# A change to a kernel

A Trainium2 kernel in raw Bass. Each change is traced through the code before it is run; then its result is given, and at the end why.

## The inputs

From the reference program:

~~~python
kernel_name = 'mk_decoder_preln_d2_seqx_r8_105e98'
~~~

The reference program's inputs, by name, type and shape:

~~~text
x: float32 [16, 128, 256]
ctx_1024: float32 [16, 128, 128]
mask_BxS2_bf1: bool [16, 128]
L0_attn_Wqkv: float32 [768, 256]
L0_attn_Wout: float32 [256, 256]
L0_xattn_Wq: float32 [256, 2048]
L0_xattn_Wk: float32 [128, 2048]
L0_xattn_Wv: float32 [128, 2048]
L0_xattn_Wo: float32 [2048, 256]
L0_xattn_gq: float32 [128]
L0_xattn_gk: float32 [128]
L0_ffn_router_weight: float32 [8, 256]
L0_ffn_sh_gate: float32 [1024, 256]
L0_ffn_sh_up: float32 [1024, 256]
L0_ffn_sh_down: float32 [256, 1024]
L0_ffn_r_gate: float32 [128, 256]
L0_ffn_r_up: float32 [128, 256]
L0_ffn_r_down: float32 [256, 128]
L1_attn_Wq: float32 [256, 256]
L1_attn_bq: float32 [256]
L1_attn_Wk: float32 [256, 64]
L1_attn_bk: float32 [64]
L1_attn_Wv: float32 [256, 64]
L1_attn_bv: float32 [64]
L1_attn_Wo: float32 [256, 256]
L1_attn_bo: float32 [256]
L1_xattn_Wq: float32 [256, 2048]
L1_xattn_Wk: float32 [128, 1024]
L1_xattn_Wv: float32 [128, 1024]
L1_xattn_Wo: float32 [2048, 256]
L1_ffn_gate_w: float32 [1024, 256]
L1_ffn_up_w: float32 [1024, 256]
L1_ffn_down_w: float32 [256, 1024]
~~~

## The kernel

This version passes the check below. Parts that the changes do not touch are left out, as marked.

~~~python
import numpy as np
import concourse.bass as bass
from concourse import mybir
from contextlib import ExitStack
F32 = mybir.dt.float32
BF16 = mybir.dt.bfloat16
F32R = mybir.dt.float32r
I32 = mybir.dt.int32
HIGH_BITS = -(1 << 12)
ALU = mybir.AluOpType
ACT = mybir.ActivationFunctionType
AX = mybir.AxisListType
P = 128
BATCHES = 16
PARTS = ((0, 0), (0, 1), (1, 0))
EMBED = 256
EC = EMBED // P
LN_EPS = 1e-5
NEG = -1e30
def nonneg(count):
    return max(count, 0) if isinstance(count, int) else count
class Chain:
    def __init__(self, engine, sem, per):
        self.engine, self.sem, self.per = engine, sem, per
    def start(self, batch):
        self.base, self.done = batch * self.per, 0
    def __call__(self, instruction):
        self.done += 1
        assert self.done <= self.per
        instruction.then_inc(self.sem, 1)
        self.engine.wait_ge(self.sem, self.base + self.done)
def pipeline(engine, step):
    step(0, 0, True, False, False)
    step(1, 1, True, True, False)
    step(2, 0, True, True, True)
    step(3, 1, True, True, True)
    with engine.Fori(4, BATCHES - 1, 2) as t:
        step(t, 0, True, True, True)
        step(t + 1, 1, True, True, True)
    step(BATCHES, 0, False, True, True)
    step(BATCHES + 1, 1, False, False, True)
SEMAPHORES = 50
class Core:
    def __init__(self, nc, ctx):
        self.nc, self.ctx = nc, ctx
        self.x = ctx.enter_context(nc.sbuf_tensor("x", [P, BATCHES * EMBED], F32))
        self.mean = ctx.enter_context(nc.sbuf_tensor("mean", [P, BATCHES], F32))
        self.variance = ctx.enter_context(nc.sbuf_tensor("variance", [P, BATCHES], F32))
        self.rstd = ctx.enter_context(nc.sbuf_tensor("rstd", [P, BATCHES], F32))
        self.minus_half = ctx.enter_context(nc.sbuf_tensor("minus_half", [P, BATCHES], F32))
        self.ident = ctx.enter_context(nc.sbuf_tensor("ident", [P, P], F32))
        self.ident_bf = ctx.enter_context(nc.sbuf_tensor("ident_bf", [P, P], BF16))
# ... lines 53 to 60 stand in the diff
        self.x_loaded = [ctx.enter_context(nc.semaphore(f"x_loaded_{c}")) for c in range(4)]
        self.weights_loaded = [ctx.enter_context(nc.semaphore(f"weights_loaded_{n}")) for n in range(6)]
    def batch_x(self, b):
        return self.x[:, bass.ds(b * EMBED, EMBED)]
    def column(self, tensor, b):
        return tensor[:, bass.ds(b, 1)]
class Layer:
    def __init__(self, core, n, name, ctx):
        self.parity, self.used = n % 2, 0
        self.core, self.nc, self.name, self.ctx = core, core.nc, name, ctx
        self.h = self.sbuf("h", [P, EMBED], F32)
        self.hT = self.sbuf("hT", [P, EC, P], F32)
        self.new_x = self.sbuf("new_x", [P, EMBED], F32)
        self.stats = self.sbuf("stats", [P, 6], F32)
        self.mean_var = self.sbuf("mean_var", [P, 2], F32)
        self.h_ready = self.sem("h_ready")
        self.hT_filled = self.sem("hT_filled")
        self.hT_ready = self.sem("hT_ready")
        self.y_filled = self.sem("y_filled")
        self.x_updated = self.sem("x_updated")
        self.tail_chain = self.sem("tail_chain")
    def sbuf(self, name, shape, dtype=F32):
        return self.ctx.enter_context(self.nc.sbuf_tensor(f"{self.name}_{name}", shape, dtype))
    def sem(self, name):
        self.used += 1
        return self.core.semaphores[self.parity][self.used - 1]
    def clear_last_layers_semaphores(self, sp):
        last = [s.num for s in self.core.semaphores[1 - self.parity]]
        assert last == list(range(last[0], last[0] + SEMAPHORES))
        sp.sem_clear(range(last[0], last[0] + SEMAPHORES))
    def pool_rstd(self, pool, b, steps):
        pool.wait_ge(self.tail_chain, steps * (b + 1))
        pool.tensor_tensor(self.core.column(self.core.rstd, b), self.core.column(self.core.variance, b),
                           self.core.minus_half[:, 0:1], ALU.pow)
    def dve_normalise(self, dve, b):
        dve.wait_ge(self.hT_filled, nonneg(b))
        dve.tensor_scalar(self.h[:, :], self.core.batch_x(b), self.core.column(self.core.mean, b),
                          self.core.column(self.core.rstd, b), ALU.subtract, ALU.mult)\
           .then_inc(self.h_ready, 1)
    def pe_transpose_h(self, pe, b, bank):
        pe.wait_ge(self.h_ready, b + 1)
        for c in range(EC):
            last = pe.transpose(bank[:, c * P:(c + 1) * P], self.h[:, c * P:(c + 1) * P],
                                self.core.ident[:, :])
        last.then_inc(self.hT_filled, 1)
    def act_copy_hT(self, act, b, bank):
        act.wait_ge(self.hT_filled, b + 1)
        act.activation(self.hT[:, :, :], bank[:, 0:EMBED].rearrange("p (c t) -> p c t", c=EC),
                       ACT.Copy).then_inc(self.hT_ready, 1)
    def dve_update_x(self, dve, b, y, chain, scale=None):
        dve.wait_ge(self.y_filled, b + 1)
# ... lines 112 to 116 left out
        update.then_inc(self.x_updated, 1)
        dve.wait_ge(self.x_updated, b + 1)
        self.dve_statistics(dve, b, chain)
    def dve_statistics(self, dve, b, chain):
        chain(dve.bn_stats(self.stats[:, :], self.new_x[:, :]))
        dve.tensor_scalar(self.core.batch_x(b), self.new_x[:, :], 1.0, None, ALU.mult)
        chain(dve.bn_aggr(self.mean_var[:, :], self.stats[:, :]))
        dve.tensor_scalar(self.core.column(self.core.mean, b), self.mean_var[:, 0:1], 1.0, None, ALU.mult)
        chain(dve.tensor_scalar(self.core.column(self.core.variance, b), self.mean_var[:, 1:2], LN_EPS,
                                None, ALU.add))
STATISTICS_STEPS = 3
def setup(nc, core, x_dram, ident_dram, weights):
    with ExitStack() as ctx:
        layer = Layer(core, 1, "setup", ctx)
# ... lines 131 to 134 left out
        PER = BATCHES // CHUNKS
# ... lines 136 to 140 left out
        def _(sp):
            for c in range(CHUNKS):
# ... lines 143 to 145 left out
                if c == 0:
                    sp.dma_start(core.ident[:, :], ident_dram).then_inc(ident_loaded, 16)
# ... lines 148 to 176 left out
def load_weights(sp, core, n, dram, parts=2):
# ... lines 178 to 183 left out
WEIGHT_PARTS = 2
SPLIT_COLUMNS = 6144
def batch_there(b):
    return not isinstance(b, int) or 0 <= b < BATCHES
def causal_attention(nc, core, dram, weights, next_weights, high_weights, low_weights):
    HEADS, D = 16, 16
    SLOTS = 4
    PER = HEADS // SLOTS
    SCALE = float(D) ** -0.5
    ROWS = 32
    TILE = 32
    HALF = D // 2
    n = 0
    with ExitStack() as ctx:
        layer = Layer(core, n, "causal", ctx)
        sem, sbuf = layer.sem, layer.sbuf
        region = core.region[n]
        at = 0
        def place(columns, pattern=None, **sizes):
            nonlocal at
            part = region[:, at:at + columns]
# ... lines 205 to 216 left out
        hT = [layer.hT, place(EC * P, "p (c t) -> p c t", c=EC)]
# ... lines 218 to 225 left out
        reciprocal = sbuf("reciprocal", [P, HEADS])
# ... lines 227 to 232 left out
        bank_h, bank_qk, bank_qkT = core.banks[5:8]
# ... lines 234 to 243 left out
        weights_high, weights_low, weights_split = sem("weights_high"), sem("weights_low"), sem("weights_split")
# ... lines 245 to 296 left out
            def step(t, s):
                if batch_there(t):
                    mask_maxima(t, s, 1)
                if batch_there(t + 1):
                    narrow_own_keys(t + 1, 1 - s)
                if batch_there(t):
                    split_weights(t, s)
                if batch_there(t + 1):
                    mask_maxima(t + 1, 1 - s, 0)
                if batch_there(t - 2):
                    layer.pool_rstd(pool, t - 2, STATISTICS_STEPS)
# ... lines 308 to 406 left out
            def update_x(b):
                dve.wait_ge(layer.y_filled, b + 1)
                dve.tensor_tensor(layer.new_x[:, :], core.batch_x(b), bank_qk[:, 0:EMBED], ALU.add)\
                   .then_inc(layer.x_updated, 1)
# ... lines 411 to 563 left out
        self.largest, self.scale, self.inverse = (layer.sbuf(f"{name}_{x}", [P, blocks])
                                                  for x in ("largest", "scale", "inverse"))
# ... lines 566 to 601 left out
def normed_cross_attention(nc, core, dram, next_weights, high_weights, low_weights):
    HEADS, D = 16, P
    GROUPS = 4
    PER = HEADS // GROUPS
# ... lines 606 to 608 left out
        layer = Layer(core, n, "cross1", ctx)
        sem, sbuf = layer.sem, layer.sbuf
        region = core.region[n % 2]
# ... lines 612 to 618 left out
        high = [sbuf(f"high{s}", [P, EC + 1, P], F32R) for s in range(2)]
        low = [sbuf(f"low{s}", [P, EC + 1, P], F32R) for s in range(2)]
        split_weights = (high_weights, low_weights)
# ... lines 622 to 624 left out
        maxima, shift, sums, reciprocal = small("maxima"), small("shift"), small("sums"), small("reciprocal")
# ... lines 626 to 628 left out
        bank_q, bank_k, bank_qT, bank_kT, bank_scores, bank_probsT, bank_out, bank_y = core.banks
# ... lines 630 to 632 left out
        high_ready, halves_ready = sem("high_ready"), sem("halves_ready")
# ... lines 634 to 688 left out
            def step(t, s):
                for g in range(GROUPS):
                    i = GROUPS * t + g
                    if there(i + 1):
                        rms_of_k(i + 1, (g + 1) % 2)
                    if there(i):
                        divide(i, g % 2)
                    if there(i + 1):
                        rms_of_q(i + 1, (g + 1) % 2)
                    if g == 2 and batch_there(t - 1):
                        layer.pool_rstd(pool, t - 1, STATISTICS_STEPS)
# ... lines 700 to 804 left out
            def update_x(b):
                dve.wait_ge(added, GROUPS * (b + 1))
                dve.tensor_tensor(layer.new_x[:, :], core.batch_x(b), bank_y[:, 0:EMBED], ALU.add)\
                   .then_inc(layer.x_updated, 1)
# ... lines 809 to 853 left out
            def turn_h(b, s):
                pe.wait_ge(layer.h_ready, b + 1)
                pe.wait_ge(context_loaded[s], loads(b, s))
                pe.wait_ge(kT_ready, nonneg(GROUPS * (b - 1) + 2))
                turn(bank_kT, [layer.h[:, 0:P], layer.h[:, P:2 * P], context[s][:, :]], layer.hT_filled)
# ... lines 859 to 938 left out
def masked_cross_attention(nc, core, dram, next_weights):
    HEADS, D = 16, P
# ... lines 941 to 943 left out
    PER = HEADS // GROUPS
    SCALE = float(D) ** -0.5
# ... lines 946 to 948 left out
    with ExitStack() as ctx:
        layer = Layer(core, n, "cross4", ctx)
        sem, sbuf = layer.sem, layer.sbuf
        region = core.region[n % 2]
        at = 0
        def weight(columns, pattern, **sizes):
            nonlocal at
            part = region[:, at:at + columns]
            at += columns
            return part.rearrange(pattern, **sizes)
# ... lines 959 to 968 left out
        hT = [layer.hT, sbuf("hT1", [P, EC, P])]
# ... lines 970 to 974 left out
        maxima, shift, sums, reciprocal = small("maxima"), small("shift"), small("sums"), small("reciprocal")
# ... lines 976 to 981 left out
        bank_q, bank_h, bank_scores = core.banks[0], core.banks[1], core.banks[2:4]
        bank_probsT, bank_out, bank_y = core.banks[4], core.banks[5], core.banks[6:8]
# ... lines 984 to 1032 left out
            def step(t, s):
                for g in range(GROUPS):
                    i = GROUPS * t + g
                    if there(i):
                        divide(i, g % 2)
                    if g == 0 and batch_there(t - 1):
                        round_slice(t - 1, 1 - s)
                    if g == 3 and batch_there(t - 1):
                        layer.pool_rstd(pool, t - 1, STATISTICS_STEPS)
            batches_in_turn(pool, step)
        @block.scalar
        def _(act):
# ... lines 1045 to 1058 left out
            def exponentials(i, x):
                act.wait_ge(shift_ready, i + 1)
                act.wait_ge(probsT_filled, nonneg(i - 1))
                for j in range(PER):
                    last = act.activation(probs[x][:, j, :], bank_scores[x][:, j * P:(j + 1) * P], ACT.Exp,
                                          scale=SCALE, bias=shift[x][:, j:j + 1])
# ... lines 1065 to 1088 left out
        def _(dve):
# ... lines 1090 to 1097 left out
            tail_step = Chain(dve, layer.tail_chain, STATISTICS_STEPS)
# ... lines 1099 to 1124 left out
            def update_x(b, s):
                dve.wait_ge(added, GROUPS * (b + 1))
                dve.tensor_tensor(layer.new_x[:, :], core.batch_x(b), bank_y[s][:, 0:EMBED], ALU.add)\
                   .then_inc(layer.x_updated, 1)
# ... lines 1129 to 1148 left out
        def _(pe):
            pe.wait_ge(core.weights_loaded[n], 16 * WEIGHT_PARTS)
            def fuse(k):
                if k >= 8:
                    pe.wait_ge(fused_ready[k % 2], (k - 8) // 2 + 1)
                bank = core.banks[k % 8]
# ... lines 1155 to 1174 left out
            def turn_h(b, s):
                pe.wait_ge(layer.h_ready, b + 1)
                pe.wait_ge(keys_loaded[s], loads(b, s))
                pe.wait_ge(layer.hT_ready, nonneg(b))
                turn(bank_h, [layer.h[:, 0:P], layer.h[:, P:2 * P], keys[s][:, :]], layer.hT_filled)
            def project_q(i, b, s, g):
                if g == 0:
                    pe.wait_ge(layer.hT_ready, b + 1)
# ... lines 1183 to 1209 left out
            def add_output(i, x, b, s, g):
                pe.wait_ge(headsT_ready, i + 1)
                if g == 0:
                    pe.wait_ge(layer.x_updated, nonneg(b - 1))
                for j in range(PER):
                    h = g * PER + j
                    last = pe.matmul(bank_y[s][:, 0:EMBED], headsT[x][:, j, :], wo[:, h, :],
                                     start=(h == 0), stop=(h == HEADS - 1))
                last.then_inc(added, 1)
            def step(t, s):
                for g in range(GROUPS):
# ... lines 1221 to 1228 left out
                    if g == 1 and batch_there(t + 1):
                        turn_h(t + 1, 1 - s)
                    if there(i + 1):
                        project_q(i + 1, b1, s1, g1)
                    if there(i - 1):
                        turn_probs(i - 1, g0 % 2)
                    if there(i - 2):
                        add_output(i - 2, g2 % 2, b2, s2, g2)
                    if there(i - 1):
                        weigh_context(i - 1, g0 % 2, b0, s0, g0)
# ... lines 1239 to 1394 stand in the diff
    GROUPS = 8
    PER = HEADS // GROUPS
    ROWS = PER * D
    SLOTS = P // ROWS
    SCALE = float(D) ** -0.5
    VW = 2 * D
    TILE = 2 * VW
    with ExitStack() as ctx:
        layer = Layer(core, n, "grouped", ctx)
        sem, sbuf = layer.sem, layer.sbuf
        region = core.region[n % 2]
        wq, wk, wo = (region[:, k * EC * EMBED:(k + 1) * EC * EMBED].rearrange("p (c n) -> p c n", c=EC)
                      for k in range(3))
        wv = region[:, 3 * EC * EMBED:3 * EC * EMBED + EC * GROUPS * D].rearrange("p (c n) -> p c n", c=EC)
# ... lines 1409 to 1422 left out
        reciprocal = sbuf("reciprocal", [P, HEADS])
# ... lines 1424 to 1436 left out
        def values_of(s, first, width):
            tiles = values[s].rearrange("p (i x) -> p i x", i=EC)[:, :, 0:P]
# ... lines 1439 to 1476 left out
            def step(t, s):
                if batch_there(t + 1):
                    narrow_q(t + 1, 1 - s)
                if batch_there(t - 2):
                    layer.pool_rstd(pool, t - 2, STATISTICS_STEPS)
                if batch_there(t + 2):
                    narrow_own_keys(t + 2, s)
# ... lines 1484 to 1557 left out
        def _(dve):
            heads_step = Chain(dve, heads_chain, 1)
            tail_step = Chain(dve, layer.tail_chain, STATISTICS_STEPS)
# ... lines 1561 to 1586 left out
            def update_x(b):
                dve.wait_ge(layer.y_filled, b + 1)
                dve.tensor_tensor(layer.new_x[:, :], core.batch_x(b), bank_misc[:, 0:EMBED], ALU.add)\
                   .then_inc(layer.x_updated, 1)
# ... lines 1591 to 1651 left out
            def project(wt):
                for m in range(EC):
                    for c in range(EC):
                        last = pe.matmul(bank_misc[:, m * P:(m + 1) * P], wt[:, c, m * P:(m + 1) * P],
                                         layer.hT[:, c, :], start=(c == 0), stop=(c == EC - 1))
                return last
# ... lines 1658 to 1675 left out
            def turn_h(b):
                pe.wait_ge(layer.h_ready, b + 1)
                for c in range(EC):
                    last = pe.transpose(bank_misc[:, c * P:(c + 1) * P], layer.h[:, c * P:(c + 1) * P],
                                        core.ident[:, :])
                last.then_inc(layer.hT_filled, 1)
# ... lines 1682 to 1732 left out
def mx_mlp(nc, core, dram, out):
    n = 5
    INTER = 1024
    TILES = INTER // P
    HALVES = INTER // 512
    GATE_UP_JOBS, WEIGHT_JOBS = 2 * EC * INTER // 512, 3 * EC * INTER // 512
    with ExitStack() as ctx:
        layer = Layer(core, n, "mx", ctx)
        sem, sbuf = layer.sem, layer.sbuf
        raw = core.region[n % 2]
        turned = core.region[1 - n % 2]
        w_gate = turned[:, 0:EC * INTER].rearrange("p (c n) -> p c n", c=EC)
        w_up = turned[:, EC * INTER:2 * EC * INTER].rearrange("p (c n) -> p c n", c=EC)
        w_down = turned[:, 2 * EC * INTER:3 * EC * INTER].rearrange("p (i n) -> p i n", i=TILES)
# ... lines 1747 to 1749 left out
        tanh = [sbuf(f"tanh{j}", [P, 512]) for j in range(HALVES)]
        gated = [sbuf(f"gated{j}", [P, 512]) for j in range(HALVES)]
        inner = [sbuf(f"inner{s}", [P, INTER]) for s in range(2)]
# ... lines 1753 to 1755 left out
        bank_h, bank_turn, bank_y = core.banks[0], core.banks[5:7], core.banks[7]
        bank_gate, bank_up = [core.banks[1], core.banks[3]], [core.banks[2], core.banks[4]]
# ... lines 1758 to 1761 left out
        half_filled, tanh_ready = sem("half_filled"), sem("tanh_ready")
        gated_ready, inner_ready = sem("gated_ready"), sem("inner_ready")
# ... lines 1764 to 1769 left out
            def step(t, s, front, middle, tail):
                if tail:
                    b = t - 2
                    sp.wait_ge(result_ready, b + 1)
                    sp.dma_start(out[bass.ds(b, 1), :, :].rearrange("b p e -> (b p) e"), result[s][:, :])\
                      .then_inc(stored[s], 16)
# ... lines 1776 to 1826 left out
        def _(dve):
            inner_step = Chain(dve, scale_chain, 5 * HALVES)
            h_step = Chain(dve, h_chain, 5)
            def step(t, s, front, middle, tail):
# ... lines 1831 to 1838 left out
                if middle:
                    b = t - 1
                    inner_step.start(b)
                    for j in range(HALVES):
# ... lines 1843 to 1846 left out
                        dve.scalar_tensor_tensor(gated[j][:, :], tanh[j][:, :], 1.0, bank_gate[j][:, :],
                                                 ALU.add, ALU.mult).then_inc(gated_ready, 1)
                        dve.wait_ge(gated_ready, i + 1)
                        dve.tensor_tensor(inner[1 - s][:, j * 512:(j + 1) * 512], gated[j][:, :], bank_up[j][:, :],
                                          ALU.mult).then_inc(inner_ready, 1)
                        dve.wait_ge(inner_rounded, nonneg(i - HALVES + 1))
                        dve.wait_ge(inner_ready, i + 1)
                        dve_scale(dve, inner[1 - s][:, j * 512:(j + 1) * 512], scratch[j], inner_step,
                                  2 * LEAST_SCALE, inner_scaled)
                if tail:
                    b = t - 2
                    dve.wait_ge(layer.y_filled, b + 1)
                    dve.wait_ge(stored[s], nonneg(16 * (b // 2) if isinstance(b, int) else (b - s) * 8))
                    dve.scalar_tensor_tensor(result[s][:, :], bank_y[:, 0:EMBED], 0.5, core.batch_x(b),
                                             ALU.mult, ALU.add).then_inc(result_ready, 1)
            pipeline(dve, step)
        @block.tensor
        def _(pe):
            def turn_weights(jobs):
                for k in jobs:
                    pe.wait_ge(weights_ready, nonneg(k - 1))
                    for i in range(4):
                        if k < GATE_UP_JOBS:
                            w, c, half = k // (2 * EC), k // 2 % EC, k % 2
                            at = w * EC * INTER + (4 * half + i) * EMBED + c * P
                        else:
                            tile, c = 2 * (k - GATE_UP_JOBS) + i // EC, i % EC
                            at = 2 * EC * INTER + c * INTER + tile * P
# ... lines 1875 to 1879 left out
            def step(t, s, front, middle, tail):
                def down(b, tiles):
                    for m in tiles:
                        if m % 4 == 0:
                            pe.wait_ge(innerT_ready, HALVES * b + m // 4 + 1)
                        last = pe.matmul(bank_y[:, 0:EMBED], innerT[:, m, :], w_down[:, m, :],
                                         start=(m == 0), stop=(m == TILES - 1))
                    return last
                for j in range(HALVES):
                    if middle:
                        b = t - 1
                        pe.wait_ge(layer.hT_ready, b + 1)
                        pe.wait_ge(inner_ready, nonneg(HALVES * (b - 1) + j + 1))
# ... lines 1893 to 1897 left out
                    if tail:
                        b = t - 2
                        pe.wait_ge(inner_rounded, HALVES * b + j + 1)
                        pe.wait_ge(innerT_ready, nonneg(HALVES * (b - 1) + j + 1))
# ... lines 1902 to 1912 left out
                if front:
                    pe.wait_ge(layer.hT_ready, nonneg(t))
# ... lines 1915 to 1917 left out
                    last.then_inc(layer.hT_filled, 1)
                if tail:
                    down(t - 2, range(TILES // 2, TILES)).then_inc(layer.y_filled, 1)
            pipeline(pe, step)
def evens_first(a):
    return a.reshape(*a.shape[:-1], -1, 8, 2).swapaxes(-1, -2).reshape(a.shape)
# ... lines 1924 to 1940 left out
def chunks(w):
    k, n = w.shape
    return w.reshape(k // P, P, n).transpose(1, 0, 2).reshape(P, -1)
def by_head(w):
    k, n = w.shape
    return w.reshape(k, n // P, P).transpose(2, 1, 0).reshape(P, -1)
def per_query_head(w):
    return np.repeat(w.reshape(*w.shape[:-1], 8, 1, 8), 4, axis=-2).reshape(*w.shape[:-1], -1)
def by_slot(w):
# ... lines 1950 to 1955 stand in the diff
    layers = [
# ... lines 1957 to 1965 stand in the diff
        [v["L1_ffn_gate_w"].reshape(-1, P, EMBED).transpose(1, 0, 2).reshape(P, -1),
         v["L1_ffn_up_w"].reshape(-1, P, EMBED).transpose(1, 0, 2).reshape(P, -1),
         v["L1_ffn_down_w"].reshape(EC, P, -1).transpose(1, 0, 2).reshape(P, -1)],
    ]
    return [np.concatenate(parts, axis=1) for parts in layers]
def build(nc, core_inputs, out):
    with ExitStack() as ctx:
        core = Core(nc, ctx)
# ... lines 1974 to 1986 stand in the diff
    values = {name: np.asarray(a) for name, a in inputs.items()}
    arrays = {"x": values["x"], "context": values["ctx_1024"], **constants()}
    arrays["gains"] = np.stack([values["L0_xattn_gq"], values["L0_xattn_gk"]], axis=1)
    head_of_row = (np.arange(P)[:, None] % 32 // 8 == np.arange(4)[None, :]).astype(np.float32)
    arrays["grouped_columns"] = np.concatenate(
        [values["L1_attn_bq"].reshape(EC, P).T, per_query_head(values["L1_attn_bk"]).reshape(EC, P).T, head_of_row],
        axis=1)
    arrays["grouped_rows"] = np.concatenate([values["L1_attn_bv"], values["L1_attn_bo"]])[None, :]
    arrays["mask"] = values["mask_BxS2_bf1"].T.view(np.uint8)
    for n, w in enumerate(packed_weights(values)):
# ... lines 1997 to 1999 left out
    drams = {name: nc.dram_tensor(f"in_{name}", a.shape, mybir.dt.from_np(a.dtype), kind="ExternalInput").ap()
             for name, a in arrays.items()}
    out = nc.dram_tensor("out", arrays["x"].shape, F32, kind="ExternalOutput").ap()
# ... lines 2003 to 2005 left out
~~~

## The check

Each version is built for the chip and then run in the instruction-level simulator with its race detector on. The run must end, and the outputs must be finite and agree with the reference within bounds. A version can fail by a data race, a semaphore race, a deadlock, NaN or inf, wrong values, a read of memory that it has not written, or a refusal by the build. The simulator fills memory that was never written with NaN and refuses most reads of bytes that still belong to an earlier tile. The race detector takes semaphore waits and drains, with what follows from them, as order. Queue order serves between TensorE's matmuls and transposes, except in the row-tile case below; on another engine it does not order a compute instruction's write after an earlier compute instruction's read, whatever the distance. It also counts as data races, when nothing orders them, two engines on one PSUM bank and 32-partition quadrant, reads included; two matmuls from different row tiles of one tiling mode into one bank and quadrant; and two Pool instructions in which different Q7 cores both read or both write the same 16 partitions, the cores being counted from each operand's start partition. A wait on an engine's compute instruction covers its earlier compute instructions. Most reads of SBUF or PSUM bytes last written under another tensor's name are refused, padding included.

## Change 1, to the kernel above

~~~diff
--- before.py
+++ after.py
@@ -53,8 +53,7 @@
         self.minus_ident_bf = ctx.enter_context(nc.sbuf_tensor("minus_ident_bf", [P, P], BF16))
         self.ones_bf = ctx.enter_context(nc.sbuf_tensor("ones_bf", [P, P], BF16))
         self.ones = ctx.enter_context(nc.sbuf_tensor("ones", [P, P], F32))
-        self.region = [ctx.enter_context(nc.sbuf_tensor("weights_even", [P, 10240], F32)),
-                       ctx.enter_context(nc.sbuf_tensor("weights_odd", [P, 12288], F32))]
+        self.region = [ctx.enter_context(nc.sbuf_tensor("weights_even", [P, 10240], F32)), None]
         self.banks = [ctx.enter_context(nc.psum_tensor(f"bank{n}", [P, 512], F32)) for n in range(8)]
         self.semaphores = [[ctx.enter_context(nc.semaphore(f"layer_{parity}_{k}")) for k in range(SEMAPHORES)]
                            for parity in ("even", "odd")]
@@ -1239,156 +1238,259 @@
             batches_in_turn(pe, step)
 def gated_mlp(nc, core, dram, next_weights):
     n = 2
-    INTER, ROUTED, EXPERTS = 1024, 128, 8
-    TILES = INTER // P
-    HALVES = 2
-    PER = TILES // HALVES
+    INTER, EXPERTS = 1024, 8
+    TILES = INTER // P + 1
+    QUAD = 4
+    QUADS = BATCHES // QUAD
+    LAST = TILES - 1
+    PER_TILE = 2 * EC * P + EMBED
+    ROUTER_AT = TILES * PER_TILE
+    COLUMNS = ROUTER_AT + EC * EXPERTS
     with ExitStack() as ctx:
         layer = Layer(core, n, "mlp", ctx)
         sem, sbuf = layer.sem, layer.sbuf
         region = core.region[n % 2]
-        at = 0
-        def weight(chunk, width):
-            nonlocal at
-            part = region[:, at:at + chunk * width].rearrange("p (c n) -> p c n", c=chunk)
-            at += chunk * width
-            return part
-        w_gate, w_up, w_down = weight(EC, INTER), weight(EC, INTER), weight(TILES, EMBED)
-        r_gate, r_up, r_down, router = weight(EC, ROUTED), weight(EC, ROUTED), weight(1, EMBED), weight(EC, EXPERTS)
-        tanh = [sbuf(f"tanh{j}", [P, 512]) for j in range(HALVES + 1)]
-        gated = [sbuf(f"gated{j}", [P, 512]) for j in range(HALVES + 1)]
-        inner = sbuf("inner", [P, TILES + 1, P])
-        top = sbuf("top", [P, EXPERTS])
-        gap, ratio, both, share, weight_half = (sbuf(f"router{k}", [P, 1]) for k in range(5))
-        x_routed = sbuf("x_routed", [P, EMBED])
-        bank_h, bank_routed, bank_y = core.banks[0], core.banks[5], core.banks[6]
-        bank_gate, bank_up = [core.banks[1], core.banks[3]], [core.banks[2], core.banks[4]]
-        PARTS = HALVES + 1
-        part_filled, tanh_ready = sem("part_filled"), sem("tanh_ready")
-        gated_ready, inner_ready = sem("gated_ready"), sem("inner_ready")
-        router_chain, gap_ready, ratio_ready = sem("router_chain"), sem("gap_ready"), sem("ratio_ready")
+        split_weights = [sbuf(f"{name}_weights", [P, COLUMNS], F32R) for name in ("high", "low")]
+        h = sbuf("all_h", [P, QUAD, EMBED])
+        hT = [sbuf(f"{name}_hT", [P, EC, QUAD * P], F32R) for name in ("high", "low")]
+        tanh = [sbuf(f"tanh{s}", [P, QUAD * P]) for s in range(2)]
+        gated = [sbuf(f"gated{s}", [P, QUAD * P]) for s in range(2)]
+        inner = [sbuf(f"inner{s}", [P, QUAD * P]) for s in range(2)]
+        halves = [[sbuf(f"{name}_inner{s}", [P, QUAD * P], F32R) for name in ("high", "low")] for s in range(2)]
+        x_routed = sbuf("x_routed", [P, QUAD, EMBED])
+        top = sbuf("top", [P, QUAD, EXPERTS])
+        gap, ratio, both, share, weight_half = (sbuf(f"router{k}", [P, QUAD]) for k in range(5))
+        bank_h, bank_y = core.banks[0:2], core.banks[6:8]
+        bank_gate, bank_up = [core.banks[2], core.banks[4]], [core.banks[3], core.banks[5]]
+        weights_high, weights_low = sem("weights_high"), sem("weights_low")
+        high_ready, low_ready = sem("high_ready"), sem("low_ready")
+        logits_filled, top_ready, gap_ready = sem("logits_filled"), sem("top_ready"), sem("gap_ready")
+        ratio_ready, share_chain = sem("ratio_ready"), sem("share_chain")
+        tile_filled, tanh_ready, gated_ready = sem("tile_filled"), sem("tanh_ready"), sem("gated_ready")
+        inner_ready, inner_high, inner_low = sem("inner_ready"), sem("inner_high"), sem("inner_low")
+        tile_down, routed_added = sem("tile_down"), sem("routed_added")
         block = ctx.enter_context(nc.Block())
-        def gate_of(j):
-            return bank_gate[j][:, :] if j < HALVES else bank_routed[:, 0:ROUTED]
-        def up_of(j):
-            return bank_up[j][:, :] if j < HALVES else bank_routed[:, ROUTED:2 * ROUTED]
-        ORDER = [HALVES, 0, 1]
+        def of_tile(weights, k):
+            return weights[:, k * PER_TILE:(k + 1) * PER_TILE]
+        def router_of(weights):
+            return weights[:, ROUTER_AT:COLUMNS]
+        DOWN_STEPS = LAST + QUAD
+        def downs(i):
+            q, k = divmod(i, TILES)
+            return nonneg(DOWN_STEPS * q + (DOWN_STEPS if k == LAST else k + 1))
+        def y_of(banks, j):
+            return banks[j // 2][:, j % 2 * EMBED:(j % 2 + 1) * EMBED]
         @block.sync
         def _(sp):
             layer.clear_last_layers_semaphores(sp)
             load_weights(sp, core, n + 1, next_weights)
         @block.gpsimd
         def _(pool):
-            def step(t, s, front, middle, tail):
-                if middle:
-                    layer.pool_rstd(pool, t - 1, STATISTICS_STEPS + 1)
-            pipeline(pool, step)
+            def low_inner(i):
+                pool.wait_ge(inner_high, i + 1)
+                pool.wait_ge(tile_down, downs(i - 2))
+                pool.tensor_tensor(halves[i % 2][1][:, :], inner[i % 2][:, :],
+                                   halves[i % 2][0][:, :].bitcast(F32), ALU.subtract).then_inc(inner_low, 1)
+            for q in range(QUADS + 1):
+                for k in range(TILES):
+                    if q < QUADS:
+                        low_inner(TILES * q + k)
+                    if q > 0 and 3 <= k < 3 + QUAD:
+                        layer.pool_rstd(pool, QUAD * (q - 1) + k - 3, STATISTICS_STEPS)
         @block.scalar
         def _(act):
-            def step(t, s, front, middle, tail):
-                if front:
-                    act.wait_ge(part_filled, nonneg(PARTS * t))
-                    layer.act_copy_hT(act, t, bank_h)
-                    for k, j in enumerate(ORDER):
-                        width = 512 if j < HALVES else ROUTED
-                        act.wait_ge(part_filled, PARTS * t + k + 1)
-                        act.wait_ge(gated_ready, nonneg(PARTS * (t - 1) + k + 1))
-                        act.activation(tanh[j][:, 0:width], gate_of(j), ACT.Tanh, scale=0.5).then_inc(tanh_ready, 1)
-                        if k == 0:
-                            act.wait_ge(gap_ready, t + 1)
-                            act.wait_ge(router_chain, nonneg(3 * t))
-                            act.activation(ratio[:, :], gap[:, :], ACT.Exp).then_inc(ratio_ready, 1)
-            pipeline(act, step)
+            act.wait_ge(core.weights_loaded[n], 16 * WEIGHT_PARTS)
+            def high_weights(k):
+                act.activation(of_tile(split_weights[0], k), of_tile(region, k), ACT.Copy).then_inc(weights_high, 1)
+            act.activation(router_of(split_weights[0]), router_of(region), ACT.Copy)
+            high_weights(0)
+            high_weights(1)
+            def high_h(q):
+                for c in range(EC):
+                    act.wait_ge(layer.hT_filled, EC * q + c + 1)
+                    act.wait_ge(tile_filled, TILES * q)
+                    act.activation(hT[0][:, c, :], bank_h[c][:, :], ACT.Copy).then_inc(high_ready, 1)
+            def tanh_of_gate(i):
+                act.wait_ge(tile_filled, i + 1)
+                act.wait_ge(gated_ready, nonneg(i - 1))
+                act.activation(tanh[i % 2][:, :], bank_gate[i % 2][:, :], ACT.Tanh, scale=0.5).then_inc(tanh_ready, 1)
+            def high_inner(i):
+                act.wait_ge(inner_ready, i + 1)
+                act.wait_ge(tile_down, downs(i - 2))
+                act.wait_ge(inner_low, nonneg(i - 1))
+                act.activation(halves[i % 2][0][:, :], inner[i % 2][:, :], ACT.Copy).then_inc(inner_high, 1)
+            def exponent(q):
+                act.wait_ge(gap_ready, q + 1)
+                act.wait_ge(share_chain, 3 * q)
+                act.activation(ratio[:, :], gap[:, :], ACT.Exp).then_inc(ratio_ready, 1)
+            high_h(0)
+            for q in range(QUADS):
+                for k in range(TILES):
+                    i = TILES * q + k
+                    if i > 0:
+                        high_inner(i - 1)
+                    tanh_of_gate(i)
+                    if k == 1:
+                        exponent(q)
+                    if q == 0 and k + 2 < TILES:
+                        high_weights(k + 2)
+                if q + 1 < QUADS:
+                    high_h(q + 1)
+            high_inner(TILES * QUADS - 1)
         @block.vector
         def _(dve):
-            router_step = Chain(dve, router_chain, 3)
-            tail_step = Chain(dve, layer.tail_chain, STATISTICS_STEPS + 1)
-            def step(t, s, front, middle, tail):
-                def gate(b, k):
-                    i, j = PARTS * b + k, ORDER[k]
-                    width = 512 if j < HALVES else ROUTED
-                    tiles = inner[:, j * PER:j * PER + width // P, :].rearrange("p j t -> p (j t)")
+            share_step = Chain(dve, share_chain, 3)
+            tail_step = Chain(dve, layer.tail_chain, STATISTICS_STEPS)
+            def low_weights(k):
+                dve.wait_ge(weights_high, k + 1)
+                dve.tensor_tensor(of_tile(split_weights[1], k), of_tile(region, k),
+                                  of_tile(split_weights[0], k).bitcast(F32), ALU.subtract).then_inc(weights_low, 1)
+            def normalise(q, j):
+                b = QUAD * q + j
+                dve.wait_ge(layer.hT_filled, EC * q)
+                dve.tensor_scalar(h[:, j, :], core.batch_x(b), core.column(core.mean, b), core.column(core.rstd, b),
+                                  ALU.subtract, ALU.mult).then_inc(layer.h_ready, 1)
+            def low_h(q):
+                for c in range(EC):
+                    dve.wait_ge(high_ready, EC * q + c + 1)
+                    dve.tensor_tensor(hT[1][:, c, :], bank_h[c][:, :], hT[0][:, c, :].bitcast(F32), ALU.subtract)\
+                       .then_inc(low_ready, 1)
+            def gate(i):
+                dve.wait_ge(tanh_ready, i + 1)
+                dve.wait_ge(inner_ready, nonneg(i - 1))
+                dve.scalar_tensor_tensor(gated[i % 2][:, :], tanh[i % 2][:, :], 1.0, bank_gate[i % 2][:, :],
+                                         ALU.add, ALU.mult).then_inc(gated_ready, 1)
+                dve.wait_ge(gated_ready, i + 1)
+                dve.wait_ge(inner_high, nonneg(i - 1))
+                dve.wait_ge(inner_low, nonneg(i - 1))
+                dve.tensor_tensor(inner[i % 2][:, :], gated[i % 2][:, :], bank_up[i % 2][:, :], ALU.mult)\
+                   .then_inc(inner_ready, 1)
+            def best_two(q):
+                dve.wait_ge(logits_filled, q + 1)
+                dve.wait_ge(gap_ready, q)
+                for j in range(QUAD):
+                    last = dve.max(top[:, j, :], bank_h[0][:, j * EXPERTS:(j + 1) * EXPERTS])
+                last.then_inc(top_ready, 1)
+                dve.wait_ge(top_ready, q + 1)
+                dve.wait_ge(ratio_ready, q)
+                dve.tensor_tensor(gap[:, :].unsqueeze(2), top[:, :, 1:2], top[:, :, 0:1], ALU.subtract)\
+                   .then_inc(gap_ready, 1)
+            def shares(q):
+                share_step.start(q)
+                dve.wait_ge(ratio_ready, q + 1)
+                dve.wait_ge(routed_added, QUAD * q)
+                share_step(dve.tensor_scalar(both[:, :], ratio[:, :], 1.0, 2.0, ALU.add, ALU.mult))
+                share_step(dve.reciprocal(share[:, :], both[:, :]))
+                share_step(dve.scalar_tensor_tensor(weight_half[:, :], ratio[:, :], 1.0, share[:, :],
+                                                    ALU.add, ALU.mult))
+            def add_routed(q):
+                dve.wait_ge(tile_down, downs(TILES * q))
+                dve.wait_ge(layer.x_updated, QUAD * q)
+                for j in range(QUAD):
+                    dve.scalar_tensor_tensor(x_routed[:, j, :], y_of(bank_h, j), weight_half[:, j:j + 1],
+                                             core.batch_x(QUAD * q + j), ALU.mult, ALU.add).then_inc(routed_added, 1)
+            def update_x(q, j):
+                b = QUAD * q + j
+                dve.wait_ge(tile_down, DOWN_STEPS * q + LAST + j + 1)
+                dve.wait_ge(routed_added, b + 1)
+                dve.scalar_tensor_tensor(layer.new_x[:, :], y_of(bank_y, j), 0.5, x_routed[:, j, :],
+                                         ALU.mult, ALU.add).then_inc(layer.x_updated, 1)
+                dve.wait_ge(layer.x_updated, b + 1)
+                tail_step.start(b)
+                layer.dve_statistics(dve, b, tail_step)
+            for j in range(QUAD):
+                normalise(0, j)
+            dve.wait_ge(weights_high, 1)
+            dve.tensor_tensor(router_of(split_weights[1]), router_of(region), router_of(split_weights[0]).bitcast(F32),
+                              ALU.subtract)
+            low_weights(0)
+            low_h(0)
+            low_weights(1)
+            for q in range(QUADS):
+                for k in range(TILES):
+                    gate(TILES * q + k)
                     if k == 0:
-                        dve.wait_ge(layer.y_filled, nonneg(b))
-                        dve.wait_ge(gap_ready, nonneg(b))
-                        dve.wait_ge(ratio_ready, nonneg(b))
-                    dve.wait_ge(tanh_ready, i + 1)
-                    dve.wait_ge(inner_ready, nonneg(i - PARTS + 1))
-                    dve.scalar_tensor_tensor(gated[j][:, 0:width], tanh[j][:, 0:width], 1.0, gate_of(j),
-                                             ALU.add, ALU.mult).then_inc(gated_ready, 1)
-                    if k == 0:
-                        dve.max(top[:, :], bank_routed[:, 2 * ROUTED:2 * ROUTED + EXPERTS])
-                    dve.wait_ge(gated_ready, i + 1)
-                    dve.tensor_tensor(tiles, gated[j][:, 0:width], up_of(j), ALU.mult).then_inc(inner_ready, 1)
-                    if k == 0:
-                        dve.wait_ge(inner_ready, i + 1)
-                        dve.tensor_tensor(gap[:, :], top[:, 1:2], top[:, 0:1], ALU.subtract)\
-                           .then_inc(gap_ready, 1)
-                if front:
-                    layer.dve_normalise(dve, t)
-                if middle:
-                    gate(t - 1, PARTS - 1)
-                    b = t - 1
-                    router_step.start(b)
-                    tail_step.start(b)
-                    dve.wait_ge(ratio_ready, b + 1)
-                    dve.wait_ge(layer.y_filled, b + 1)
-                    router_step(dve.tensor_scalar(both[:, :], ratio[:, :], 1.0, 2.0, ALU.add, ALU.mult))
-                    router_step(dve.reciprocal(share[:, :], both[:, :]))
-                    router_step(dve.scalar_tensor_tensor(weight_half[:, :], ratio[:, :], share[:, 0:1], share[:, :],
-                                                         ALU.mult, ALU.add))
-                    tail_step(dve.scalar_tensor_tensor(x_routed[:, :], bank_y[:, EMBED:2 * EMBED], weight_half[:, 0:1],
-                                                       core.batch_x(b), ALU.mult, ALU.add))
-                    dve.scalar_tensor_tensor(layer.new_x[:, :], bank_y[:, 0:EMBED], 0.5, x_routed[:, :],
-                                             ALU.mult, ALU.add).then_inc(layer.x_updated, 1)
-                    dve.wait_ge(layer.x_updated, b + 1)
-                    layer.dve_statistics(dve, b, tail_step)
-                if front:
-                    gate(t, 0)
-                    gate(t, 1)
-            pipeline(dve, step)
+                        best_two(q)
+                    if k == 1:
+                        shares(q)
+                    if q > 0 and k in (1, 2):
+                        update_x(q - 1, 2 * k - 2)
+                        update_x(q - 1, 2 * k - 1)
+                    if k == 3:
+                        add_routed(q)
+                    if q + 1 < QUADS and 4 <= k < 4 + QUAD:
+                        normalise(q + 1, k - 4)
+                    if q == 0 and k + 2 < TILES:
+                        low_weights(k + 2)
+                if q + 1 < QUADS:
+                    low_h(q + 1)
+            for j in range(QUAD):
+                update_x(QUADS - 1, j)
         @block.tensor
         def _(pe):
-            pe.wait_ge(core.weights_loaded[n], 16 * WEIGHT_PARTS)
-            def step(t, s, front, middle, tail):
-                if front:
-                    pe.wait_ge(layer.hT_ready, nonneg(t))
-                    layer.pe_transpose_h(pe, t, bank_h)
-                if middle:
-                    b = t - 1
-                    pe.wait_ge(layer.x_updated, nonneg(b))
-                    pe.wait_ge(inner_ready, PARTS * b + 1)
-                    pe.matmul(bank_y[:, EMBED:2 * EMBED], inner[:, TILES, :], r_down[:, 0, :], start=True, stop=True)
-                    for j in range(HALVES):
-                        pe.wait_ge(inner_ready, nonneg(PARTS * b + j + 2))
-                        for m in range(j * PER, (j + 1) * PER):
-                            last = pe.matmul(bank_y[:, 0:EMBED], inner[:, m, :], w_down[:, m, :],
-                                             start=(m == 0), stop=(m == TILES - 1))
-                    last.then_inc(layer.y_filled, 1)
-                if front:
-                    pe.wait_ge(layer.hT_ready, t + 1)
-                    def project(out, wt, m):
-                        for c in range(EC):
-                            last = pe.matmul(out, wt[:, c, m * P:(m + 1) * P], layer.hT[:, c, :],
-                                             start=(c == 0), stop=(c == EC - 1))
-                        return last
-                    for k, j in enumerate(ORDER):
-                        if j == HALVES:
-                            pe.wait_ge(gap_ready, nonneg(t))
-                            pe.wait_ge(inner_ready, nonneg(PARTS * (t - 1) + k + 1))
-                            project(bank_routed[:, 0:ROUTED], r_gate, 0)
-                            project(bank_routed[:, ROUTED:2 * ROUTED], r_up, 0)
-                            for c in range(EC):
-                                last = pe.matmul(bank_routed[:, 2 * ROUTED:2 * ROUTED + EXPERTS], layer.hT[:, c, :],
-                                                 router[:, c, :], start=(c == 0), stop=(c == EC - 1))
+            def turn_h(q):
+                pe.wait_ge(layer.h_ready, QUAD * (q + 1))
+                pe.wait_ge(routed_added, QUAD * q)
+                for c in range(EC):
+                    for j in range(QUAD):
+                        last = pe.transpose(bank_h[c][:, j * P:(j + 1) * P], h[:, j, c * P:(c + 1) * P],
+                                            core.ident[:, :])
+                    last.then_inc(layer.hT_filled, 1)
+            def route(q):
+                pe.wait_ge(low_ready, EC * (q + 1))
+                pe.wait_ge(weights_low, 1)
+                jobs = [(c, a, b) for c in range(EC) for a, b in PARTS]
+                for j in range(QUAD):
+                    for m, (c, a, b) in enumerate(jobs):
+                        at = ROUTER_AT + c * EXPERTS
+                        last = pe.matmul(bank_h[0][:, j * EXPERTS:(j + 1) * EXPERTS], hT[a][:, c, j * P:(j + 1) * P],
+                                         split_weights[b][:, at:at + EXPERTS],
+                                         start=(m == 0), stop=(m == len(jobs) - 1))
+                last.then_inc(logits_filled, 1)
+            def gate_and_up(i, k):
+                if i < TILES:
+                    pe.wait_ge(weights_low, k + 1)
+                pe.wait_ge(inner_ready, nonneg(i - 1))
+                jobs = [(c, a, b) for c in range(EC) for a, b in PARTS]
+                for which, bank in enumerate((bank_gate[i % 2], bank_up[i % 2])):
+                    for m, (c, a, b) in enumerate(jobs):
+                        at = k * PER_TILE + (which * EC + c) * P
+                        last = pe.matmul(bank[:, :], split_weights[b][:, at:at + P], hT[a][:, c, :],
+                                         start=(m == 0), stop=(m == len(jobs) - 1))
+                last.then_inc(tile_filled, 1)
+            def down(q, k):
+                i = TILES * q + k
+                at = k * PER_TILE + 2 * EC * P
+                pe.wait_ge(inner_low, i + 1)
+                if k == 0:
+                    pe.wait_ge(top_ready, q + 1)
+                if k == 1:
+                    pe.wait_ge(layer.x_updated, QUAD * q)
+                for j in range(QUAD):
+                    for m, (a, b) in enumerate(PARTS):
+                        if k == 0:
+                            start, stop = m == 0, m == len(PARTS) - 1
                         else:
-                            pe.wait_ge(inner_ready, nonneg(PARTS * (t - 1) + k + 1))
-                            for m in range(PER):
-                                project(bank_gate[j][:, m * P:(m + 1) * P], w_gate, j * PER + m)
-                            for m in range(PER):
-                                last = project(bank_up[j][:, m * P:(m + 1) * P], w_up, j * PER + m)
-                        last.then_inc(part_filled, 1)
-            pipeline(pe, step)
+                            start, stop = k == 1 and m == 0 and j % 2 == 0, k == LAST and m == len(PARTS) - 1
+                        last = pe.matmul(y_of(bank_h if k == 0 else bank_y, j),
+                                         halves[i % 2][a][:, j * P:(j + 1) * P], split_weights[b][:, at:at + EMBED],
+                                         start=start, stop=stop, skip_group_check=(k > 0))
+                    if k == LAST or j == QUAD - 1:
+                        last.then_inc(tile_down, 1)
+            turn_h(0)
+            for q in range(QUADS):
+                route(q)
+                for k in range(TILES):
+                    gate_and_up(TILES * q + k, k)
+                    if q > 0 and k == 0:
+                        down(q - 1, LAST)
+                    if k >= 2 and k < LAST:
+                        down(q, k - 2)
+                if q + 1 < QUADS:
+                    turn_h(q + 1)
+                down(q, LAST - 2)
+                down(q, LAST - 1)
+            down(QUADS - 1, LAST)
 def grouped_attention(nc, core, dram, next_weights):
     n = 3
     HEADS, D = 32, 8
@@ -1950,6 +2052,9 @@
     return w.reshape(2, 4, 2, 16, -1).transpose(0, 2, 1, 3, 4).reshape(w.shape)
 def by_tile(w):
     return w.reshape(2, 4, 4, 8, -1).transpose(1, 0, 2, 3, 4).reshape(w.shape)
+def by_inner_tile(gate, up, down):
+    tiles = [slice(k, k + P) for k in range(0, gate.shape[0], P)]
+    return [part for t in tiles for part in (chunks(gate[t].T), chunks(up[t].T), chunks(down[:, t].T))]
 def packed_weights(v):
     wqkv = v["L0_attn_Wqkv"]
     wq, wk, wv = wqkv.reshape(3, EMBED, EMBED)
@@ -1957,9 +2062,9 @@
         [chunks(np.concatenate([evens_first(wq.T), evens_first(wk.T)], axis=1)), chunks(wv.T),
          chunks(by_slot(v["L0_attn_Wout"].T))],
         [chunks(v["L0_xattn_Wq"]), v["L0_xattn_Wk"], by_head(v["L0_xattn_Wv"]), chunks(v["L0_xattn_Wo"])],
-        [chunks(v["L0_ffn_sh_gate"].T), chunks(v["L0_ffn_sh_up"].T), chunks(v["L0_ffn_sh_down"].T),
-         chunks(v["L0_ffn_r_gate"].T), chunks(v["L0_ffn_r_up"].T), chunks(v["L0_ffn_r_down"].T),
-         chunks(v["L0_ffn_router_weight"].T)],
+        by_inner_tile(v["L0_ffn_r_gate"], v["L0_ffn_r_up"], v["L0_ffn_r_down"])
+        + by_inner_tile(v["L0_ffn_sh_gate"], v["L0_ffn_sh_up"], v["L0_ffn_sh_down"])
+        + [chunks(v["L0_ffn_router_weight"].T)],
         [chunks(v["L1_attn_Wq"]), chunks(per_query_head(v["L1_attn_Wk"])), chunks(by_tile(v["L1_attn_Wo"])),
          chunks(v["L1_attn_Wv"])],
         [by_head(v["L1_xattn_Wq"]), by_head(v["L1_xattn_Wk"]), by_head(v["L1_xattn_Wv"]), chunks(v["L1_xattn_Wo"])],
@@ -1974,13 +2079,15 @@
         weights = [core_inputs[f"weights_{n}"] for n in range(6) if f"weights_{n}" in core_inputs]
         setup(nc, core, core_inputs["x"], core_inputs["identity"], weights)
         with nc.sbuf_tensor("high_weights", [P, SPLIT_COLUMNS], F32R) as high_weights, \
-                nc.sbuf_tensor("low_weights", [P, SPLIT_COLUMNS], F32R) as low_weights:
+                nc.sbuf_tensor("low_weights", [P, SPLIT_COLUMNS], F32R) as low_weights, \
+                nc.sbuf_tensor("weights_odd_early", [P, 12288], F32) as core.region[1]:
             causal_attention(nc, core, core_inputs, weights[0], weights[1], high_weights, low_weights)
             normed_cross_attention(nc, core, core_inputs, weights[2], high_weights, low_weights)
-        gated_mlp(nc, core, core_inputs, weights[3])
-        grouped_attention(nc, core, core_inputs, weights[4])
-        masked_cross_attention(nc, core, core_inputs, weights[5])
-        mx_mlp(nc, core, core_inputs, out)
+        with nc.sbuf_tensor("weights_odd_late", [P, 6144], F32) as core.region[1]:
+            gated_mlp(nc, core, core_inputs, weights[3])
+            grouped_attention(nc, core, core_inputs, weights[4])
+            masked_cross_attention(nc, core, core_inputs, weights[5])
+            mx_mlp(nc, core, core_inputs, out)
 def kernel(**inputs):
     import concourse.bacc as bacc
     from concourse.bass_utils import run_bass_kernel_spmd
~~~

### Trace

1. Hunks in order.
- Core: `region[1]` becomes None; `weights_odd` (12288 fp32) leaves Core.
- `gated_mlp`: rewritten for QUADS=4 quads of 4 batches, TILES=9, PER_TILE=768, ROUTER_AT=6912, COLUMNS=6928. New SBUF: `split_weights`, `h`, `hT`, `tanh`, `gated`, `inner`, `halves`, `x_routed`, `top`, router columns. Banks: h 0-1, gate 2/4, up 3/5, y 6-7. New semaphores; DOWN_STEPS=12.
- `by_inner_tile` and the packing of layer 2: routed tile first, 8 shared tiles, router.
- `build`: `weights_odd_early` [P,12288] for layers 0-1, `weights_odd_late` [P,6144] for layers 2-5.

2. Regions. Layer 3's weights are loaded by `load_weights(sp, core, n + 1, ...)` in `gated_mlp`, inside the late scope: 3·512+2·64=1664 columns. Layer 5's: 3·2048=6144, an exact fit. Layer 2 reads `region[0]`, 6928 ≤ 10240, the same total as before. What `setup` does with regions is left out.

3. Space in `gated_mlp`, bytes per partition. Core: x 16384, four columns 256, identities and ones 1792, `weights_even` 40960, late 24576: 83968. Layer: h, hT, new_x 3072, stats 32; `split_weights` 55424; `all_h` 4096; hT 8192; tanh, gated, inner 12288; halves 8192; x_routed 4096; small 208: 95600. Total 179568, about 175 KiB, well under about 208 KiB. In layers 0-1 usage is unchanged.

4. `tile_down` counts. Per quad, tiles 0..7 give 1 each and tile 8 gives 4: 12. `downs(i)` = 12q+k+1, or 12q+12 for k=8. `downs(-2)`: divmod gives (-1,7), -12+8 → 0; `downs(-1)` → 0. PE issues downs in ascending tile order: d0..d5, d6, d7, then d8 after the next quad's tile 0. Counts match.

5. Slot parity. Slots are `i % 2` on the global index; i-2 is always the previous user. `gate_and_up(i)` waits `inner_ready ≥ i-1`, the up read of tile i-2, which follows the gate read on DVE and `tanh_ready` for ACT's read. `tanh_of_gate(i)` waits `gated_ready ≥ i-1`. ACT and DVE on bank_gate: DVE waits `tanh_ready ≥ i+1`. `inner` rewrite waits `inner_high` and `inner_low ≥ i-1`. `halves` rewrites wait `downs(i-2)`, and the high half waits Pool's read by `inner_low`. All closed.

6. Deadlock at the quad edge, q=0→1. PE: gu8, turn_h(1), d6, d7, route(1), gu9, d8, gu10, gu11, d9. ACT: hi7, tanh8, high_h(1), hi8, tanh9, hi9, tanh10, exponent(1). turn_h(1) needs `h_ready ≥ 8`, given by normalise at DVE k=4..7, and `routed_added ≥ 4` at k=3. hi7 needs d5, issued after gu7. hi8 needs d6, which needs `inner_low ≥ 7`. d7 needs low_inner(7): hi7 and d5. gu9 needs `inner_ready ≥ 8`. d8 needs low_inner(8): hi8, d6. hi9 needs d7. hi10 needs d8. `route(1)` needs low_h(1), after gate(8) on DVE, which needs tanh8. No cycle. `down(1,1)` waits `x_updated ≥ 4`, issued after gu12; DVE gives it after gate(11), needing `tile_down ≥ 12`, from d8. Start-up: ACT's high_weights(k+2) after tanh k, DVE's low_weights(k+2) after gate k, PE's gu(k) waits `weights_low ≥ k+1`; acyclic.

7. bank_h. turn_h writes, ACT reads bank c after `hT_filled`, DVE after `high_ready`. ACT on bank 1 and DVE on bank 0 differ. `route` writes bank 0 after `low_ready ≥ 2(q+1)`. `down(q,0)` writes banks 0-1 after `top_ready ≥ q+1`. `add_routed` waits `downs(9q)`=12q+1. The next turn_h waits `routed_added ≥ 4(q+1)`. Ordered throughout. `hT[0]` rewrite waits `tile_filled ≥ 9q`, covering route by PE order; DVE's earlier read of `hT[0]` is covered through `low_ready` → route → `tile_filled`. `hT[1]` inherits the order through `high_ready`.

8. bank_y. `update_x(q, j)` waits `tile_down ≥ 12q + 8 + j + 1`. In `down(q, LAST)` each j increments: j=0 gives 12q+9. `y_of(bank_y, j)` places j=0 and j=1 in bank 6, columns 0-255 and 256-511; j=2 and 3 in bank 7. Does the DVE read of j=0 wait for PE's j=1 writes into the same bank? Its wait is only 12q+9. The Trainium skill, "PSUM — Partial Sum Buffer", states that two engines on one bank and quadrant collide even at disjoint columns; all 128 partitions are involved here.

9. For q<3, does another wait close it? `update_x(0,0)` comes after gate(10) on DVE, which waits `tanh_ready ≥ 11`; tanh10 waits `tile_filled ≥ 11`, from gu10, which PE issues after d8. A wait on an engine's compute instruction covers its earlier compute instructions, so all of d8 is covered. The same holds for q=1 and 2.

10. For q=3: PE order is gu35, d(3,6), d(3,7), d(3,8). DVE after gate(35) runs `update_x(3,0)`: waits `tile_down ≥ 45`, `routed_added ≥ 13`. Gate(35) knows PE only up to gu35, and through `inner_high ≥ 34`, `inner_low ≥ 34` up to `downs(31)`. 45 is raised by the last j=0 matmul. The three j=1 matmuls into bank 6 wait on nothing from DVE, and DVE's read of bank 6 waits on nothing after them. Likewise `update_x(3,2)` waits 47 and reads bank 7 while j=3 matmuls are unordered; DVE's waits between give no PE knowledge beyond 46, then 47. Two engines on one bank and quadrant, unordered on every schedule.

11. Earlier places, briefly. Accumulation in bank_y: start only at k=1, m=0, even j; odd j finds cleared bits and overwrites at disjoint columns, the idiom in the same skill page. `x_routed` rewrite waits `x_updated ≥ 4q`. `weight_half` rewrite waits `routed_added ≥ 4q`; `both`, `share` follow the chain. `top` rewrite waits `gap_ready ≥ q`; `gap` rewrite waits `ratio_ready ≥ q`; `ratio` rewrite waits `share_chain ≥ 3q`. `h` rewrite waits `hT_filled ≥ 2q`. Router split: ACT's copy is covered by `weights_high ≥ 1`, DVE's by `weights_low ≥ 1`. `pool_rstd(b)` waits 3(b+1), matching the chain of 3; rstd of b was read earlier on DVE and is covered by that wait. In `dve_statistics`, the batch_x write follows `routed_added ≥ b+1`.

12. Router weight. Before: ratio·share+share; now (ratio+1)·share: the same value up to rounding. Tanh and Exp share a table set. Each DVE instruction takes at most one PSUM input; Pool touches only SBUF, from partition 0. Compute engines write F32R, DMA does not. Whether the builder accepts `skip_group_check` and these F32R shapes is not visible in the printed lines.

13. Weighing. Counts, space and values hold, and no cycle appears. The one fault traced is certain: in the last quad, DVE reads bank 6 after 45 while PE's j=1 matmuls write that bank, with no later PE event to cover them as steps 9 had. The run is expected to stop on that PSUM bank conflict.

Verdict before the run: it fails with a data race (chance of passing: 12 in 100).

### Result

The version failed with a data race.

~~~text
PsumBankConflict: PSUM bank conflict (core 0): DVE READ(bank6) and the earlier PE WRITE(bank6) both use PSUM bank 6, partitions 0-31, and nothing orders them: the earlier instruction is PE instruction #4090 and engine DVE is only synchronized with PE instructions through #4087.
Prior Instruction I-6773 :  PE Matmult out=[dt.float32@bank6_set+256:[[512, 128], [1, 256]]] in=[dt.float32r@mlp_high_weights_set+6656:[[6928, 128], [1, 256]], dt.float32r@mlp_low_inner1_set+128:[[512, 128], [1, 128]]] start_tensor_calc=False stop_tensor_calc=True tile_size=(128, 128) tile_position=(0, 0)  update:S[layer_even_21]++1
Current Instruction I-5635 : DVE TensorScalarPtr wait:S[layer_even_22]>=13 out=[dt.float32@mlp_new_x_set:[[256, 128], [1, 256]]] in=[dt.float32@bank6_set:[[512, 128], [1, 256]], 0.5, dt.float32@mlp_x_routed_set:[[1024, 128], [1, 256]]] op0=AluOpType.mult reverse0=False op1=AluOpType.add reverse1=False apply_transpose=False is_tensor_scalar_addr=False is_scalar_tensor_tensor=True is_tensor_tensor_scan=False negate_second_output=False  update:S[layer_even_4]++1
~~~

## Trying a fix

Step 10 found it. The reader, waiting for `layer_even_22` >= 13, is `update_x(3, 0)`: its count 45 covers PE through #4087. #4090 is the last j=1 matmul, at `bank6` + 256. The read needs 46; j=2, 3 need 48 for bank 7.

~~~diff
--- before.py
+++ after.py
@@ -1392,5 +1392,5 @@
             def update_x(q, j):
                 b = QUAD * q + j
-                dve.wait_ge(tile_down, DOWN_STEPS * q + LAST + j + 1)
+                dve.wait_ge(tile_down, DOWN_STEPS * q + LAST + j // 2 * 2 + 2)
                 dve.wait_ge(routed_added, b + 1)
                 dve.scalar_tensor_tensor(layer.new_x[:, :], y_of(bank_y, j), 0.5, x_routed[:, j, :],
~~~

The wait becomes 12q+10 for j=0, 1 and 12q+12 for j=2, 3, so both halves of a bank are written before DVE reads it; PE then writes only the other bank. No deadlock arises: `down(q, LAST)` waits on nothing from these updates, and its last count stays 12q+12. `add_routed` already waits for the whole routed tile. The remaining risk is a later fault in layers 3 to 5 or wrong values, which the stop hid. Chance of passing: 86 in 100.

The patched version passed the check.

The pass confirms the waits 46, 46, 48, 48 under the check; the patched version was not run on a chip. The patch cures the fault: every read of `bank_y` now follows both column halves of its bank. It gives up only the overlap of a read with the matmuls into the other half, which the rule forbids. The bank 7 conflict was never reported by itself, since the first run stopped at bank 6.

## Why change 1 failed

The rule is in the Trainium skill, "PSUM — Partial Sum Buffer", and the check applies it: two engines must not use one bank and quadrant together, even at disjoint columns. Before the change, both halves of `bank_y` were read only after `y_filled`, raised by the last matmul of the batch.

On a chip, an overlap would raise `PSUM_COLLISION` and could corrupt the read (not run).

The trace in hindsight. Steps 8 and 10 decided it: the bank sharing, then the last quad, where the cover of step 9 is missing.

Step 2 left open what `setup` does with the regions, on lines that are left out; both runs got through it. The failing run had already built and simulated up to the last quad, which settles step 12's doubt about `skip_group_check` and the F32R shapes for the build; the pass adds the values.

To carry over. When two outputs share one PSUM bank and the producer increments once per output, check that every access by another engine to the same bank and quadrant is ordered before or after each matmul there, whichever columns they use. Trace the final loop trip separately: a later PE event that orders the earlier trips may be missing there.
